# A change to a kernel

A Trainium2 kernel in raw Bass. Each change is traced through the code before it is run; then its result is given, and at the end why.

## The inputs

The reference program's inputs, by name, type and shape:

~~~text
x: float32 [2, 512, 128]
ctx_1024: float32 [2, 77, 128]
g_xattn: float32 [4]
g_ffn: float32 [4]
L0_xattn_Wq: float32 [128, 128]
L0_xattn_Wk: float32 [128, 128]
L0_xattn_Wv: float32 [128, 128]
L0_xattn_Wp: float32 [128, 128]
L0_xattn_focusing_factor: float32 []
L0_ffn_norm_weight: float32 [128]
L0_ffn_router_weight: float32 [16, 128]
L0_ffn_router_bias: float32 [16]
L0_ffn_fc1_weight: float32 [16, 512, 128]
L0_ffn_fc1_bias: float32 [16, 512]
L0_ffn_fc2_weight: float32 [16, 128, 512]
L0_ffn_fc2_bias: float32 [16, 128]
L1_xattn_Wq: float32 [128, 128]
L1_xattn_Wk: float32 [128, 128]
L1_xattn_Wv: float32 [128, 128]
L1_xattn_Wo: float32 [128, 128]
L1_xattn_pre_g: float32 [128]
L1_xattn_pre_b: float32 [128]
L1_xattn_ln_g: float32 [128]
L1_xattn_ln_b: float32 [128]
L1_ffn_Wq: float32 [128, 128]
L1_ffn_bq: float32 [128]
L1_ffn_Wk: float32 [128, 128]
L1_ffn_bk: float32 [128]
L1_ffn_Wv: float32 [128, 128]
L1_ffn_bv: float32 [128]
L1_ffn_Wo: float32 [128, 128]
L1_ffn_bo: float32 [128]
L1_ffn_Wg: float32 [128, 8]
L1_ffn_bg: float32 [8]
L1_ffn_W1: float32 [8, 128, 512]
L1_ffn_b1: float32 [8, 512]
L1_ffn_W2: float32 [8, 512, 128]
L1_ffn_b2: float32 [8, 128]
L1_ffn_g1: float32 [128]
L1_ffn_be1: float32 [128]
L1_ffn_g2: float32 [128]
L1_ffn_be2: float32 [128]
L2_xattn_W_q: float32 [128, 128]
L2_xattn_W_k: float32 [128, 128]
L2_xattn_W_v: float32 [128, 128]
L2_xattn_W_o: float32 [128, 128]
L2_xattn_b_o: float32 [128]
L2_ffn_router_w: float32 [128, 9]
L2_ffn_router_b: float32 [9]
L2_ffn_w1: float32 [8, 128, 512]
L2_ffn_w2: float32 [8, 512, 128]
L3_xattn_ln_gamma: float32 [128]
L3_xattn_ln_beta: float32 [128]
L3_xattn_w_q: float32 [128, 1024]
L3_xattn_w_kv: float32 [128, 2048]
L3_xattn_w_out: float32 [1024, 128]
L3_xattn_b_out: float32 [128]
L3_xattn_gate: float32 [1]
L3_ffn_w_router: float32 [128, 8]
L3_ffn_w1: float32 [8, 128, 512]
L3_ffn_b1: float32 [8, 512]
L3_ffn_w2: float32 [8, 512, 128]
L3_ffn_b2: float32 [8, 128]
~~~

## The kernel

This version passes the check below. Parts that the changes do not touch are left out, as marked.

~~~python
from contextlib import ExitStack
import numpy as np
import concourse.bass as bass
from concourse import mybir
F32 = mybir.dt.float32
BF16 = mybir.dt.bfloat16
U32 = mybir.dt.uint32
ALU = mybir.AluOpType
ACT = mybir.ActivationFunctionType
AX = mybir.AxisListType
P = 128
D = 128
B = 2
N = 512
T = B * N
NT = T // P
HT = NT // B
C = 77
F = 512
FC = F // P
SLOTS = 64
E0 = 16
E = 8
# ... lines 24 to 26 left out
RING = 6
# ... lines 28 to 32 left out
UPW = 2 * F + FC
BLOCKS = 15
ALL = B * BLOCKS
LATER = BLOCKS - E
LAST = 5
ROWS = BLOCKS * P + N
NEG = -3.0e38
W_PARTS = [("ctxT", B * C), ("L0_WqT", D), ("L0_WkT", D), ("L0_WvT", D), ("L0_WpT", D), ("L0_routerT", 32), ("router_b", 1),
           ("L1x_Wq", D), ("L1x_Wk", D), ("L1x_Wv", D), ("L1x_Wo", D),
           ("L1f_Wq", D), ("L1f_WqR", D), ("L1f_Wk", D), ("L1f_WkR", D), ("L1f_Wv", D), ("L1f_Wo", D),
           ("L1f_Wg", E), ("L2x_WqT", D), ("L2x_Wk", D), ("L2x_Wv", D), ("L2x_Wo", D), ("L2f_router", E + 1),
           ("L3x_wqT", 1024), ("L3x_wk", 1024), ("L3x_wv", 1024), ("L3x_wout", 1024), ("L3f_router", E),
           ("pre_g", 1), ("pre_b", 1), ("L3_gamma", 1), ("L3_beta", 1),
           ("norm_col", 1), ("bq", 1), ("bqR", 1), ("bk", 1), ("bkR", 1)]
R_PARTS = [("g_xattn", 4), ("g_ffn", 4), ("gate", 1), ("focus", 1), ("ln_g", D), ("ln_b", D),
           ("bv", D), ("bo", D), ("g1", D), ("be1", D), ("g2", D), ("be2", D), ("bg", E),
           ("L2_bo", D), ("L2_router_b", E + 1), ("b_out", D)]
C_PARTS = [("ident", P), ("mask16", 16), ("mask8", 8), ("mask2", 2), ("blocks", D), ("order8", 8), ("order9", 9),
           ("own16", 16), ("cos", N), ("sin", N), ("iota", SLOTS // 2), ("pairsel", PAIRS * P), ("earlier", P), ("same", P),
           ("tri", P // 2), ("ones16", P // 2), ("base8", E), ("over8", E), ("later", 7), ("spare", HT), ("last_id", LAST), ("count128", P), ("fills", 3)]
# ... lines 53 to 64 left out
def shape_constants():
# ... lines 66 to 82 left out
    put("cos", np.repeat(np.cos(emb).T, 16, 0))
    put("sin", np.repeat((np.sin(emb) * sign).T, 16, 0))
# ... lines 85 to 88 left out
    same = p[:, None] % 32 == p[None] % 32
    put("same", same)
    put("earlier", same & (p[:, None] // 32 < p[None] // 32))
# ... lines 92 to 99 left out
    put("base8", np.tile(P * np.arange(E), (P, 1)))
    put("over8", np.tile(P * (E - 1) - P * np.arange(E), (P, 1)))
# ... lines 102 to 104 left out
    put("last_id", P * (BLOCKS - LAST + np.arange(LAST)[None]) + p[:, None])
    put("spare", BLOCKS * P + P * np.arange(HT)[None] + p[:, None])
    return c
def build(nc, wpack, rpack, cpack, ones_in, ctx_rows, x_in, up0, up, b_l0, b2_l1, b2_l3, scratch, rows, out):
    with ExitStack() as ctx:
# ... lines 110 to 112 left out
        def sem(name):
            if name not in sems:
                sems[name] = ctx.enter_context(nc.semaphore(name))
            return sems[name]
# ... lines 117 to 121 left out
        B2 = sb("B2", [E, 2, D])
        RINGW = sb("RINGW", [P, RING, UPW])
        X = sb("X", [P, NT, D])
        XH = sb("XH", [P, NT, D])
        HTR = sb("HTR", [P, T])
        Y = sb("Y", [P, NT, D])
        YT = sb("YT", [P, T])
# ... lines 129 to 146 left out
        COMBT = sb("COMBT", [16, T])
# ... lines 148 to 155 left out
        PS = ctx.enter_context(nc.psum_tensor("PS", [P, 8, 512], F32))
# ... lines 157 to 162 left out
        def c(name, rows=P):
            at, n = C_AT[name]
            return Ct[0:rows, at:at + n]
# ... lines 166 to 182 left out
        QF = big(P, T).rearrange("p (t d) -> p t d", t=NT)
        QT = big(P, T)
        big_at[0] = 0
        LG, LW, ONESR = (big(P, T // 4) for _ in range(3))
        OVER, EVEN, OVERC, EVENC = (big(P, T // 4) for _ in range(4))
# ... lines 188 to 190 left out
        BOUND, TOTALS = big(P, 1), big(P, 2)
        S0 = big(P, NT * T, BF16).rearrange("p (t s) -> p t s", t=NT)
        S0T = big(P, PAIRS * T, BF16).rearrange("p (q t) -> p q t", q=PAIRS)
# ... lines 194 to 199 left out
        def cross_buffers(at, tiles_at, k, heads, chunks):
# ... lines 201 to 216 left out
            else:
                x["qc"] = big(P, T).rearrange("p (b n) -> p b n", b=B)
            return x
        CROSS = {1: cross_buffers(16592, 0, 1, 8, 1), 2: cross_buffers(FC * N * 2, 0, 2, 16, 1),
                 3: cross_buffers(FC * N * 2, 0, 3, 16, 8)}
        big_at[0] = 0
        QS = big(75, 16 * T, BF16).rearrange("p (h t) -> p h t", h=16)
        KS = big(75, 16 * T, BF16).rearrange("p (h t) -> p h t", h=16)
        VS = big(P, NT * 16 * 32).rearrange("p (t h d) -> p t h d", t=NT, h=16)
        flat_acc = ACC[:, :, :].rearrange("p t d -> p (t d)")
        PIE = [RINGW[:, j, 0:512].bitcast(BF16) for j in range(6)]
# ... lines 228 to 238 left out
        XT = [big(P, FC * P) for _ in range(2)]
        HBLK = [big(P, FC * P).rearrange("p (c s) -> p c s", c=FC) for _ in range(2)]
        YS = [YT[:, n * D:(n + 1) * D] for n in range(4)]
        XS1 = big_from(7000, P, BLOCKS * D).rearrange("p (n d) -> p n d", n=BLOCKS)
# ... lines 243 to 250 left out
        def rows_in(k, lo, hi):
            if k == 1:
                return XS1[:, lo:hi, :]
            return Y[:, lo:hi, :] if hi <= E else XS2[:, lo - E:hi - E, :]
        class Route:
            def __init__(self, b):
# ... lines 257 to 264 left out
                self.filled = a[:, 148:172].rearrange("p (e m) -> p e m", e=E)
                self.hot = HOT[b]
                self.expert = a[:, 116:123]
                self.expert_int = a[:, 124:131].bitcast(U32)
# ... lines 269 to 290 left out
        ROUTE = [Route(b) for b in range(B)]
        TRI, ONES16 = c("tri").bitcast(BF16), c("ones16").bitcast(BF16)
        ROUTE_AT = 15
        def group_of(g):
            return range(4 * (g % 4), min(4 * (g % 4) + 4, BLOCKS))
        def routed(k):
            return E + 1 if k == 2 else E
        def route(k, b):
            return B * (k - 1) + b
# ... lines 300 to 312 left out
        def turn_at(k, g):
            if k > 1 and g in LATER_TURN:
                return LATER_TURN[g]
            first = BLOCKS * (g // 4) + group_of(g).start
            before = BLOCKS * ((g - 1) // 4) + group_of(g - 1).start
# ... lines 318 to 320 left out
        def ring_slot(n):
            return (E0 + n) % RING
# ... lines 323 to 346 left out
        class Steps:
# ... lines 348 to 353 left out
            def settle(self, name):
                self.told[name] = self.told.get(name, 0) + 1
                self.eng.wait_ge(sem(name), self.told[name])
            def counted(self, name, n):
                self.told[name] += n
# ... lines 359 to 368 left out
        def _(sp):
# ... lines 370 to 380 left out
            def load_experts(lo, hi):
                for n in range(lo, hi):
                    if n >= RING:
                        sp.wait_ge(sem("expert_used"), n - RING + 1)
                    sp.dma_start(RINGW[:, n % RING, :], up0[n] if n < E0 else up[n - E0]).then_inc(sem(f"expert_loaded{n % RING}"), 16)
            load_experts(0, E0)
            for b in range(B):
                fill = up0.rearrange("e p n -> (e p) n")[0:ROWS * D // (2 * F), 0:2 * F]
                sp.dma_start(rows[b].rearrange("(r a) d -> r (a d)", a=2 * F // D), fill).then_inc(sem("rows_filled"), 16)
# ... lines 390 to 422 left out
            def load_block(n):
                k, b, i = n // ALL + 1, n % ALL // BLOCKS, n % BLOCKS
                if i < E:
                    src = up[E * (k - 1) + i]
                else:
                    if i == E:
                        sp.wait_ge(sem("experts_known"), route(k, b) + 1)
                    chosen = ROUTE[b].expert_int[0:1, i - E:i - E + 1]
                    src = up[sp.value_load(chosen, min_val=0, max_val=E - 1) + E * (k - 1)]
# ... lines 432 to 436 left out
                sp.dma_start(RINGW[:, r % RING, :], src).then_inc(sem(f"expert_loaded{r % RING}"), 16)
            def load_rows(k, b):
# ... lines 439 to 443 left out
                for n, (lo, hi) in enumerate(((0, 4), (4, 8), (8, BLOCKS))):
# ... lines 445 to 450 left out
            for k in (1, 2, 3):
                load_rows(k, 0)
                for i in range(ALL):
# ... lines 454 to 456 left out
                    if k == 3 and i == SPLIT_AT + 1:
                        sp.wait_ge(sem("slots_sent"), 1)
                        sp.dma_start(rows[1][BLOCKS * P:BLOCKS * P + 16, :].rearrange("r (p n) -> (r p) n", n=16), ROUTE[1].sent)\
                            .then_inc(sem("slots_stored"), 16)
                    if k == 3 and i == SPLIT_AT + 3:
                        sp.wait_ge(sem("slots_stored"), 16)
                        every = rows[1][BLOCKS * P:BLOCKS * P + 16, :].rearrange("(o r) p -> o (r p)", o=1)
# ... lines 464 to 467 left out
                    b, m = i // BLOCKS, i % BLOCKS
# ... lines 469 to 481 left out
        def _(pool):
# ... lines 483 to 518 left out
            def cross_setup(k, heads, chunks):
                x = CROSS[k]
                for ch in range(chunks):
                    hs = slice(2 * ch, 2 * ch + 2) if chunks > 1 else slice(0, heads)
                    n = hs.stop - hs.start
                    mask = c({2: "mask2", 8: "mask8", 16: "mask16"}[n])
                    pool.wait_ge(sem("x_kv_raw"), (k - 1) + ch // 3 + 1)
                    for b in range(B):
                        if k < 3:
                            nc.gpsimd.tensor_tensor(x["kt"][:, b, hs, :], bc(x["raw"][0][:, ch, b, :], n, 1), bc(mask, C, 2), ALU.mult)
                        units = [(hs.start // 8, hs)] if n == 2 else [(u, slice(8 * u, 8 * u + 8)) for u in range(heads // 8)]
                        for u, part in units:
                            m = part.stop - part.start
                            at = (part.start - 8 * u) * C
                            dst = x["vt"][ch % len(x["vt"])][:, b, u, at:at + m * C].rearrange("p (h k) -> p h k", h=m)
                            ins = nc.gpsimd.tensor_tensor(dst, bc(x["raw"][1][:, ch, b, :], m, 1),
# ... lines 535 to 558 left out
            def dispatch(k, b, t):
                for i in range(2):
                    at = bass.IndirectOffsetOnAxis(ap=ROUTE[b].slot_int[:, i, t:t + 1], axis=0)
                    nc.gpsimd.indirect_dma_start(rows[b], at, XH[:, HT * b + t, :], None).then_inc(sem(f"dispatched{b}"), 16)
            def dispatch_first(k):
                pool.wait_ge(sem("slots_known"), route(k, 0) + 1)
# ... lines 565 to 568 left out
            def dispatch_second(k):
                pool.wait_ge(sem("slots_known"), route(k, 1) + 1)
# ... lines 571 to 574 left out
            def stored(k, b):
                end = ALL * (k - 1) + BLOCKS * (b + 1) - (LAST if (k, b) == (3, 1) else 0)
                for n in range(end - 4, end):
                    pool.wait_ge(sem(f"block_stored{n % 4}"), 16 * (n // 4 + 1))
            def bring(k, b):
                slots = ROUTE[b].slot_int
                if (k, b) == (3, 1):
                    pool.wait_ge(sem("near_known"), 1)
                    slots = ROUTE[b].near_int
# ... lines 584 to 648 left out
        def _(act):
# ... lines 650 to 741 left out
            def half_exp(k, b):
                act.wait_ge(sem("router_shifted"), 1 + route(k, b) + 1)
# ... lines 744 to 790 left out
            for b in range(B):
                act.wait_ge(sem("l0_products"), L0_AT["logits"] + b + 1)
                quads = slice(64 * b, 64 * b + 64)
                nc.scalar.activation(LG[quads, :], PS[quads, b, 0:T // 4], ACT.Identity, bias=w("router_b")[quads, :])\
# ... lines 795 to 810 left out
            for q in range(PAIRS):
# ... lines 812 to 814 left out
                for j in range(2):
                    for ch in range(FC):
                        at = ch * P + j * SLOTS
                        bias = RINGW[:, (2 * q + j) % RING, 2 * F + ch:2 * F + ch + 1]
                        ins = nc.scalar.activation(HST[q % 2][:, ch, j * SLOTS:(j + 1) * SLOTS],
# ... lines 820 to 826 left out
            def blocks(k, func):
                base = ALL * (k - 1)
# ... lines 829 to 841 left out
                for n in range(ALL):
                    act.wait_ge(sem("block_hidden"), base + n + 1)
                    if k == 2:
                        ins = nc.scalar.activation(HBLK[n % 2].rearrange("p c s -> p (c s)"), PS[:, 1 + n % 2, :], func)
                    else:
                        for ch in range(FC):
                            ins = nc.scalar.activation(HBLK[n % 2][:, ch, :], PS[:, 1 + n % 2, ch * P:(ch + 1) * P], func,
                                                       bias=RINGW[:, ring_slot(base + n), 2 * F + ch:2 * F + ch + 1])
# ... lines 850 to 860 left out
                    if k in GATED and n - 1 in COMB_AT[k]:
                        b = COMB_AT[k].index(n - 1)
                        act.wait_ge(sem("comb_turned"), GATED[k] + b + 1)
                        nc.scalar.activation(COMBT[0:E, cols(b)], PS[0:E, 5, :], ACT.Copy).then_inc(sem("combt_ready"), 1)
# ... lines 865 to 920 left out
        def _(dve):
# ... lines 922 to 1038 left out
                focus_max(1 + b, P, HT)
            def focus_scales():
                focus_scale(0, C, B)
                for b in range(B):
                    focus_scale(1 + b, P, HT)
            count_larger(FALL[0][:, :], 8, c("order8"), focus_scales)
            keep(0, KF[:, :, :]).then_inc(sem("l0_k_ready"), 1)
            st.settle("l0_k_ready")
            for b in range(B):
                keep(1 + b, QF[:, half(b), :]).then_inc(sem("qf_ready"), 1)
                st.settle("qf_ready")
            for b in range(B):
                dve.wait_ge(sem("l0_products"), L0_AT["sums"] + b + 1)
                st.do(v.scalar_tensor_tensor(out=KVM[:, b, 0:D], in0=PS[:, 2 + b, 0:D], scalar=1.0 / N,
                                             in1=c("blocks"), op0=ALU.mult, op1=ALU.mult))
                st.do(v.tensor_scalar(SM[:, 24:25], PS[:, 2 + b, D:D + 1], 1.0 / C, None, ALU.mult))
                v.tensor_scalar(KVM[:, b, D:D + 16], c("own16"), SM[:, 24:25], None, ALU.mult)\
                    .then_inc(sem("l0_state_ready"), 1)
                st.settle("l0_state_ready")
            for b in range(B):
                dve.wait_ge(sem("l0_products"), L0_AT["y"] + b + 1)
                y = PS[:, 2 * b:2 * b + 2, :].rearrange("p k (j n) -> p (k j) n", n=256)
                z = RG[:, 0:64].rearrange("p (t h) -> p t h", t=HT)
                st.do(v.tensor_scalar(z, y[:, :, D:D + 16], 1e-6, None, ALU.add))
                st.do(v.reciprocal(z, z))
                v.tensor_tensor(Y[:, half(b), :].rearrange("p t (i h) -> p t i h", i=8),
                                y[:, :, 0:D].rearrange("p t (i h) -> p t i h", i=8), bc(z, 8, 2), ALU.mult)\
                    .then_inc(sem("y_ready"), 1)
                st.settle("y_ready")
            dve.wait_ge(sem("tg_ready"), 1)
            for b in range(B):
                dve.wait_ge(sem("l0_products"), L0_AT["o"] + b + 1)
                add_to_x(b, tiles(4 + b), 0)
                ln_stats(b, X)
            for b in range(B):
                ln_apply(b, X, B - 1 - b).then_inc(sem("xn_ready"), 1)
                st.settle("xn_ready")
            def router(k, n, src):
                gl = GL[:, :, 0:n]
                st.do(v.tensor_copy(GL.rearrange("p (q h) e -> p q h e", h=2), src))
                st.do(v.tensor_reduce(G1[:, :], gl, AX.X, ALU.max))
                v.tensor_tensor(gl, gl, bc(G1[:, :], n, 2), ALU.subtract).then_inc(sem("router_shifted"), 1)
                st.settle("router_shifted")
                dve.wait_ge(sem("router_exp"), k + 1)
                st.do(v.tensor_reduce(G1[:, :], GM[:, :, 0:n], AX.X, ALU.add))
                st.do(v.reciprocal(G1[:, :], G1[:, :]))
                st.do(v.tensor_tensor(GR[:, :, 0:n], GM[:, :, 0:n], bc(G1[:, :], n, 2), ALU.mult))
            rest_ready(dve)
            st.do(v.memset(ONESR[:, :], 1.0))
            st.do(v.memset(BOUND[:, :], 0.0))
            dve.wait_ge(sem("l0_logits_ready"), 2)
            src = LG
            for n in range(SLOTS // 8):
                top = TOP[:, 8 * n:8 * n + 8]
                st.do(v.max(top, src))
                if n < SLOTS // 8 - 1:
                    st.do(v.match_replace(LW, top, src, NEG))
                src = LW
            for q in range(4):
                ins = v.tensor_copy(TOPS.rearrange("e (n q i) -> e q n i", q=4, i=8)[:, q],
                                    TOP[32 * q:32 * q + E0, :].rearrange("e (n i) -> e n i", i=8))
            ins.then_inc(sem("lists_ready"), 1)
            st.settle("lists_ready")
            for n in range(SLOTS // 8):
                heads = TOPS[:, 0:32 * (n + 1)]
                st.do(v.max(M8[:, :], heads))
                if n < SLOTS // 8 - 1:
                    st.do(v.match_replace(heads, M8[:, :], heads, NEG))
            for q in range(4):
                ins = v.tensor_copy(BOUND[32 * q:32 * q + E0, :], M8[:, 7:8])
            st.do(ins)
            st.do(v.tensor_scalar(OVER, LG, BOUND[:, 0:1], None, ALU.is_gt))
            st.do(v.tensor_scalar(EVEN, LG, BOUND[:, 0:1], None, ALU.is_equal))
            st.do(v.tensor_tensor_scan(OVERC, ONESR, OVER, 0.0, ALU.mult, ALU.add))
            st.do(v.tensor_tensor_scan(EVENC, ONESR, EVEN, 0.0, ALU.mult, ALU.add))
            v.tensor_copy(TOTALS[:, 0:1], OVERC[:, T // 4 - 1:T // 4])
            v.tensor_copy(TOTALS[:, 1:2], EVENC[:, T // 4 - 1:T // 4]).then_inc(sem("totals_ready"), 1)
            dve.wait_ge(sem("totals_summed"), 1)
            st.do(v.scalar_tensor_tensor(out=OVER, in0=OVERC, scalar=PS[:, 3, 508:509], in1=OVER, op0=ALU.add, op1=ALU.mult))
            st.do(v.scalar_tensor_tensor(out=EVEN, in0=EVENC, scalar=PS[:, 3, 509:510], in1=EVEN, op0=ALU.add, op1=ALU.mult))
            st.do(v.tensor_tensor(EVEN, EVEN, OVER, ALU.add))
            v.scalar_tensor_tensor(out=LW, in0=EVEN, scalar=SLOTS + 0.5, in1=EVEN, op0=ALU.is_lt, op1=ALU.mult)\
                .then_inc(sem("places_ready"), 1)
            st.settle("places_ready")
            dve.wait_ge(sem("places_turned"), 1)
            places = PS[:, 3, 0:2 * P].rearrange("p (h q e) -> p q h e", h=2, q=4)[:, :, :, 0:E0]
            twice = TMP2[:, 0:NT * E0].bitcast(BF16).rearrange("p (t e j) -> p t e j", t=NT, j=2)
            for j in range(2):
                ins = v.tensor_copy(twice[:, :, :, j].rearrange("p (q h) e -> p q h e", h=2), places)
            st.do(ins)
            place = twice[:, :, :, 0]
            for t in range(NT):
                slots = c("iota").bitcast(BF16).rearrange("p (s j) -> p s j", j=2)
                v.tensor_tensor(S0[:, t, :].rearrange("p (e s j) -> p e s j", e=E0, j=2), bc(slots, E0, 1),
                                bc(twice[:, t], SLOTS // 2, 2), ALU.is_equal).then_inc(sem("slots_ready"), 1)
                st.settle("slots_ready")
            dve.wait_ge(sem("l0_logits_turned"), 1)
            router(0, E0, PS[:, 2, 0:2 * P].rearrange("p (h q e) -> p q h e", h=2, q=4)[:, :, :, 0:E0])
            st.do(v.scalar_tensor_tensor(out=GS[:, :, :], in0=place, scalar=0.0, in1=GR[:, :, :], op0=ALU.is_gt, op1=ALU.mult))
            st.do(v.tensor_reduce(G2[:, :], GS[:, :, :], AX.X, ALU.add))
            st.do(v.tensor_scalar(G2[:, :], G2[:, :], 1e-37, None, ALU.max))
            st.do(v.reciprocal(G2[:, :], G2[:, :]))
            st.do(v.tensor_tensor(GS[:, :, :], GS[:, :, :], bc(G2[:, :], E0, 2), ALU.mult))
            split3([WP[:, :, i, :] for i in range(3)], GS[:, :, :], GM[:, :, :]).then_inc(sem("shares_ready"), 1)
            st.settle("shares_ready")
            dve.wait_ge(sem("shares_gathered"), 1)
            both = TMP[:, 0:6 * PAIRS].rearrange("p (q i j) -> p q i j", q=PAIRS, j=2)
            own = c("mask2").unsqueeze(1).unsqueeze(1).to_broadcast([P, PAIRS, 3, 2])
            gathered = PS[:, 7, 0:6 * PAIRS].rearrange("p (q i j) -> p q i j", q=PAIRS, j=2)
            st.do(v.tensor_tensor(both, gathered, own, ALU.mult))
            st.do(v.tensor_reduce(GSL[:, :], both.rearrange("p q i j -> p q (i j)"), AX.X, ALU.add))
            for q in range(PAIRS):
                dve.wait_ge(sem("expert_used"), 2 * q + 2)
                st.do(v.tensor_scalar(TMP[:, 0:D], PS[:, 3 - q % 2, 0:D], GSL[:, q:q + 1], None, ALU.mult))
                split3([YP[:, q, i, :] for i in range(3)], TMP[:, 0:D], TMP2[:, 0:D]).then_inc(sem("yp_ready"), 1)
                st.settle("yp_ready")
            def next_apply(b):
                ln_apply(b, X).then_inc(sem("xh_ready"), 1)
                st.settle("xh_ready")
            def level0_out(b):
                dve.wait_ge(sem("scattered"), b + 1)
                add_to_x(b, tiles(4 + b), 4)
                ln_stats(b, X)
            level0_out(0)
            next_apply(0)
            def attended_bias(k, b):
                bias = r({2: "L2_bo", 3: "b_out"}[k])
                st.do(v.tensor_tensor(X[:, half(b), :], X[:, half(b), :], bc(bias, HT, 1), ALU.add))
            def cross_tiles(k, heads, tail, before):
                x = CROSS[k]
                per = heads // 8
                units = NT * per
                for s in range(units + 6):
                    if s >= 6 and (s - 5) % per == 0:
                        t = (s - 5) // per - 1
                        dve.wait_ge(sem("x_pv_done"), UNITS0[k] + per * (t + 1))
                        tail(t, PS[:, 7, 0:D])
                    if k > 1 and s == HALF_STEP:
                        ln_stats(0, X, True)
                        assert norms[0] == NORM_OF[k, 0]
                    if s < units:
                        a = x["sc"][s % 4][:, 0:UK].rearrange("p (n h k) -> p n h k", n=2, k=C)
                        raw = PS[:, 2 * (s % 2):2 * (s % 2) + 2, 0:4 * C].rearrange("p n (h k) -> p n h k", k=C)
                        ntop = NTOP[:, s % 2, :].rearrange("p (n h) -> p n h", h=4)
                        dve.wait_ge(sem("x_s_done"), UNITS0[k] + s + 1)
                        if s >= 4:
                            dve.wait_ge(sem("x_p_turned"), 2 * UNITS0[k] + 2 * (s - 3))
                        if k == 1:
                            st.do(v.tensor_scalar(a, raw, 1e4, -1e4, ALU.min, ALU.max))
                            raw = a
                        st.do(v.tensor_reduce(ntop, raw, AX.X, ALU.max, negate=True))
                        v.tensor_tensor(a[:, 0], raw[:, 0], bc(ntop[:, 0], C, 2), ALU.add).then_inc(sem("x_s_shifted"), 1)
                        st.settle("x_s_shifted")
                    if 1 <= s <= units:
                        u = s - 1
                        a = x["sc"][u % 4][:, 0:UK].rearrange("p (h k) -> p h k", k=C)
                        dve.wait_ge(sem("x_s_exp"), UNITS0[k] + u + 1)
                        if u >= 4:
# ... lines 1197 to 1225 left out
                    if k > 1 and s == units + 5:
                        ln_stats(1, X)
                        st.counted("xh_ready", B)
# ... lines 1229 to 1232 left out
            def route_shift(k, b):
                n = routed(k)
                gl, top = GL[:, half(b), 0:n], G1[:, half(b)]
                dve.wait_ge(sem("logits_done"), route(k, b) + 1)
# ... lines 1237 to 1243 left out
            def route_picks(k, b):
                ro, n = ROUTE[b], routed(k)
# ... lines 1246 to 1248 left out
                dve.wait_ge(sem("router_exp"), 1 + route(k, b) + 1)
# ... lines 1250 to 1260 left out
                v.tensor_tensor(ro.both, ro.hot[:, 0, :, 0:E], ro.hot[:, 1, :, 0:E], ALU.add).then_inc(sem("picked"), 1)
                st.settle("picked")
                if k == 2:
                    st.do(v.tensor_copy(GC[:, half(b), E:E + 1], c("spare").unsqueeze(2)))
            def route_gates(k, b):
                ro, n = ROUTE[b], routed(k)
# ... lines 1267 to 1278 left out
            def route_slots(k, b):
                ro, n = ROUTE[b], routed(k)
                table = GC[:, half(b), 0:n]
                gm = table[:, :, 0:E]
                dve.wait_ge(sem("ranked"), route(k, b) + 1)
                ranks = PS[:, route_bank(k, b), 64:64 + 5 * E].rearrange("p (t e) -> p t e", e=E)
                total, rank = ranks[:, HT, :], ranks[:, 0:HT, :]
                st.do(v.tensor_tensor(ro.filled, bc(total, 3, 2), bc(c("fills"), E, 1), ALU.is_gt))
# ... lines 1287 to 1293 left out
                own = TMP2[:, 2 * HT * (E + 1) * b:2 * HT * (E + 1) * b + 2 * HT * n].rearrange("p (i t e) -> p i t e", i=2, t=HT)
# ... lines 1295 to 1298 left out
                st.do(v.tensor_tensor(ro.passed, bc(ro.upto, LATER, 1), bc(c("later"), E, 2), ALU.is_le))
                st.do(v.tensor_reduce(ro.expert, ro.passed, AX.X, ALU.add))
                v.tensor_scalar(ro.expert_int, ro.expert, float(E - 1), None, ALU.min).then_inc(sem("experts_known"), 1)
                st.settle("experts_known")
            def place_ranks(k, b):
                ro = ROUTE[b]
                ranks = PS[:, route_bank(k, b), 64:64 + HT * E].rearrange("p (t e) -> p t e", e=E)[:, :, 0:HT]
                st.do(v.scalar_tensor_tensor(out=ro.placed, in0=ranks, scalar=1.0, in1=ro.both[:, :, 0:HT], op0=ALU.add, op1=ALU.mult))
            def place_rows(b, t):
                v.tensor_tensor(PLACED[t], bc(c("count128"), HT, 1), bc(ROUTE[b].placed[:, t, :], P, 2), ALU.is_equal)\
                    .then_inc(sem("rows_placed"), 1)
            def combine_tiles(k, b, tiles_of):
                ro = ROUTE[b]
# ... lines 1312 to 1332 left out
            def split_last():
                ro = ROUTE[1]
# ... lines 1335 to 1339 left out
                limit = float(P * (BLOCKS - LAST))
# ... lines 1341 to 1365 left out
            def blocks(k, after):
                base = ALL * (k - 1)
                for i in range(ALL):
                    n = base + i
# ... lines 1370 to 1379 left out
                    if i == RANK_AT[k]:
                        if k > 1:
                            dve.wait_ge(sem("ranked"), route(k, 1) + 1)
# ... lines 1383 to 1548 left out
        def _(pe):
# ... lines 1550 to 1565 left out
            def cross_kv(k, r, chunks, wk, wv, keys):
# ... lines 1567 to 1569 left out
                for ch in range(lo, hi):
                    at = (ch - lo) * B * C
                    mm(PS[:, 6, at:at + B * C], wk[:, ch * D:(ch + 1) * D], keys, start=True, stop=True)
                    ins = mm(PS[:, 7, at:at + B * C], wv[:, ch * D:(ch + 1) * D], w("ctxT"), start=True, stop=True)
                ins.then_inc(sem("x_kv_done"), 1)
            def cross_scored(k, r, wq):
# ... lines 1576 to 1583 left out
                for i in range(2):
# ... lines 1585 to 1589 left out
                    for ch in range(3 * r, min(3 * r + 3, 8)):
                        at = (ch - 3 * r) * B * C
                        ins = mm(PS[:, 6 + i, at:at + B * C], wq[rows, ch * D:(ch + 1) * D],
                                 x["raw"][0][rows, ch, :, :].rearrange("p b k -> p (b k)"), start=True, stop=True)
                ins.then_inc(sem("x_scored_done"), 1)
            def cross_vw(k, n, units, wo):
# ... lines 1596 to 1604 left out
                for i in range(UB):
# ... lines 1606 to 1610 left out
                    for pair in pairs:
                        ch = 4 * u + pair
                        ins = mm(out_i, x["vt"][ch % 2][:, b, u, i * P:(i + 1) * P], wo[:, ch * D:(ch + 1) * D],
# ... lines 1614 to 1676 left out
                    if s == TURN_STEP[k]:
                        turn(tm, 1, XH, "xh_ready", norms + 2, bank=6)
                    if k == 1 and s == QUERY_STEP:
                        turned(tm, 1)
                        query(1)
                    if k > 1 and s == HALF_STEP + 1:
                        turn(tm + 1, 0, XH, "xh_ready", norms + 3)
            def route_bank(k, b):
                return 1 if (k, b) == (1, 0) else 5 if k > 1 and b else 6
            def half_logits(k, b, m):
                turned(m, b)
                n = routed(k)
                for t in range(HT):
                    ins = mm(PS[:, route_bank(k, b), t * 16:t * 16 + n], tile_of(HTR, b, t), w(ROUTER[k]), start=True, stop=True)
                ins.then_inc(sem("logits_done"), 1)
            def half_ranks(k, b):
                pe.wait_ge(sem("picked"), route(k, b) + 1)
                both = ROUTE[b].both
                for t in range(HT + 1):
                    at = PS[:, route_bank(k, b), 64 + t * E:64 + (t + 1) * E]
                    for t2 in range(min(t + 1, HT)):
                        ins = mm(at, TRI if t2 == t else ONES16, both[:, t2, :], start=(t2 == 0), stop=(t2 == min(t, HT - 1)))
                ins.then_inc(sem("ranked"), 1)
            def blocks(k, m, norms, next_m=None, next_norm=None):
                base = ALL * (k - 1)
                def rows_turn(g):
                    b, at = g // 4, group_of(g)
                    if at.start in (0, 4, 8):
                        pe.wait_ge(sem(f"rows_loaded{b}_{at.start // 4}"), 16 * k)
                    if g:
                        pe.wait_ge(sem("rows_turned_ready"), 8 * (k - 1) + g)
                    for n, i in enumerate(at):
                        ins = tp(PS[:, 0, n * P:(n + 1) * P], rows_in(k, i, i + 1)[:, 0, :], ident)
                    ins.then_inc(sem("rows_turned"), 1)
                def direct_rows(b):
                    if b:
                        pe.wait_ge(sem("rows_turned_ready"), 8 * (k - 1) + 4 * b)
                    for half in range(2):
                        for t in range(HT):
                            pe.wait_ge(sem("rows_placed"), HT * placed(k, b) + t + 1)
                            places = PLACED[t][:, 2 * half:2 * half + 2, :].rearrange("p e r -> p (e r)")
                            ins = mm(PS[:, (0, 5)[half], 0:2 * P], XH[:, HT * b + t, :], places, start=(t == 0), stop=(t == HT - 1))
                        ins.then_inc(sem(("half_placed", "rows_turned")[half]), 1)
                def first(n):
                    b, i = n // BLOCKS, n % BLOCKS
                    g = 4 * b + i // 4
                    expert_ready(pe, E0 + base + n)
                    if k > 1 and i < 2:
                        pe.wait_ge(sem("half_ready"), placed(k, b) + 1)
                    else:
                        pe.wait_ge(sem("rows_turned_ready"), 8 * (k - 1) + g + 1)
                    if base + n >= 2:
                        pe.wait_ge(sem("block_gelu"), base + n - 1)
                    for ch in range(FC):
                        ins = mm(PS[:, 1 + n % 2, ch * P:(ch + 1) * P], RINGW[:, ring_slot(base + n), ch * P:(ch + 1) * P],
                                 XT[g % 2][:, (i % 4) * P:(i % 4 + 1) * P], start=True, stop=True)
                    ins.then_inc(sem("block_hidden"), 1)
                def second(n):
                    pe.wait_ge(sem("block_gelu"), base + n + 1)
                    if base + n >= 2:
                        pe.wait_ge(sem("block_copied"), base + n - 1)
                    for ch in range(FC):
                        ins = mm(PS[:, 3 + n % 2, 0:D], HBLK[n % 2][:, ch, :],
                                 RINGW[:, ring_slot(base + n), F + ch * D:F + (ch + 1) * D], start=(ch == 0), stop=(ch == FC - 1))
                    ins.then_inc(sem("block_out"), 1)
                def add_last(n):
                    j = n - (ALL - LAST)
                    pe.wait_ge(sem("last_placed"), j + 1)
                    pe.wait_ge(sem("block_copied"), base + n + 1)
                    for t in range(HT):
                        ins = mm(PS[:, 7, t * D:(t + 1) * D], SL[:, j, t * P:(t + 1) * P], YS[(base + n) % 4],
                                 start=(j == 0 and t == 0), stop=(j == LAST - 1 and t == HT - 1))
                    ins.then_inc(sem("last_added"), 1)
                if k == 1:
                    rows_turn(0)
                else:
                    direct_rows(0)
                first(0)
                for n in range(ALL):
                    if n + 1 < ALL:
                        first(n + 1)
                    second(n)
                    if k == 3 and n - 1 >= ALL - LAST:
                        add_last(n - 1)
                    for g in range(1, 8):
                        if n == turn_at(k, g):
                            if k > 1 and g == 4:
                                direct_rows(1)
                            else:
                                rows_turn(g)
                    if n == TURN_AT[k]:
                        turn(m, 1, XH, "xh_ready", norms)
                    if n == LOGITS_AT[k]:
                        half_logits(k, 1, m)
                    if n == RANK_AT[k]:
                        half_ranks(k, 1)
                    if k in GATED and n in COMB_AT[k]:
                        b = COMB_AT[k].index(n)
                        pe.wait_ge(sem("gates_dense"), GATED[k] + b + 1)
                        if b:
                            pe.wait_ge(sem("bias_added"), GATED[k] + b)
                        else:
                            pe.wait_ge(sem("slots_known"), route(k, 1) + 1)
                        for t in range(HT):
                            ins = tp(PS[0:E, 5, t * P:(t + 1) * P], GC[:, HT * b + t, 0:E], ident)
                        ins.then_inc(sem("comb_turned"), 1)
                    if k in GATED and n - 2 in COMB_AT[k]:
                        b = COMB_AT[k].index(n - 2)
                        pe.wait_ge(sem("combt_ready"), GATED[k] + b + 1)
                        for t in range(HT):
                            ins = mm(PS[:, 5, t * D:(t + 1) * D], COMBT[0:E, (HT * b + t) * P:(HT * b + t + 1) * P],
                                     B2[:, 0 if k == 1 else 1, :], start=True, stop=True)
                        ins.then_inc(sem("moe_bias"), 1)
                    if k < 3 and n in PREPARE_AT[k]:
                        if k == 1 and n == PREPARE_AT[k][0]:
                            pe.wait_ge(sem("slots_known"), route(k, 1) + 1)
                        wk, wv = (("L2x_Wk", "L2x_Wv"), ("L3x_wk", "L3x_wv"))[k - 1]
                        cross_kv(k + 1, PREPARE_AT[k].index(n), 1 if k == 1 else 8, w(wk), w(wv), w("ctxT"))
                    if k < 3 and n in SCORED_AT[k]:
                        cross_scored(k + 1, SCORED_AT[k].index(n), w(("L2x_WqT", "L3x_wqT")[k - 1]))
                    if k < 3 and n in VW_AT[k]:
                        cross_vw(k + 1, VW_AT[k].index(n), 2, w(("L2x_Wo", "L3x_wout")[k - 1]))
                    if k < 3 and n == NEXT_AT[k]:
                        pe.wait_ge(sem("x_vw_ready"), VW0[k + 1] + 4)
                        turn(next_m, 0, XH, "xh_ready", next_norm)
                if k == 3:
                    add_last(ALL - 1)
            for b in range(B):
                ct = w("ctxT")[:, b * C:(b + 1) * C]
                mm(PS[0:C, 0, b * D:(b + 1) * D], ct, w("L0_WkT"), start=True, stop=True)
                ins = mm(PS[0:C, 1, b * D:(b + 1) * D], ct, w("L0_WvT"), start=True, stop=True)
            ins.then_inc(sem("l0_products"), 1)
            for b in range(B):
                turn(0, b, XH, "xh_ready", b + 1)
            for b in range(B):
                turned(0, b)
                for j in range(HT):
                    ins = mm(PS[:, 4 + b, j * P:(j + 1) * P], tile_of(HTR, b, j), w("L0_WqT"), start=True, stop=True)
                ins.then_inc(sem("l0_products"), 1)
            pe.wait_ge(sem("l0_k_ready"), 1)
            for b in range(B):
                mm(PS[:, 2 + b, 0:D + 1], KF[:, b, :], VA[:, b, 0:D + 1], start=True, stop=True).then_inc(sem("l0_products"), 1)
            for b in range(B):
                turn(1, b, QF, "qf_ready", b + 1)
            for b in range(B):
                turned(1, b)
                pe.wait_ge(sem("l0_state_ready"), 2)
                for j in range(HT):
                    ins = mm(PS[:, 2 * b + j // 2, (j % 2) * 256:(j % 2) * 256 + D + 16], tile_of(QT, b, j), KVM[:, b, :],
                             start=True, stop=True)
                ins.then_inc(sem("l0_products"), 1)
            for b in range(B):
                turn(2, b, Y, "y_ready", b + 1)
            for b in range(B):
                turned(2, b)
                for j in range(HT):
                    ins = mm(PS[:, 4 + b, j * P:(j + 1) * P], tile_of(YT, b, j), w("L0_WpT"), start=True, stop=True)
                ins.then_inc(sem("l0_products"), 1)
            rest_ready(pe)
            for b in range(B):
                turn(3, b, XH, "xn_ready", b + 1)
            for b in range(B):
                turned(3, b)
                for q in (2 * b, 2 * b + 1):
                    ins = mm(PS[32 * q:32 * q + 32, b, 0:T // 4], w("L0_routerT"), HTR[:, q * T // 4:(q + 1) * T // 4],
                             start=True, stop=True)
                ins.then_inc(sem("l0_products"), 1)
            pe.wait_ge(sem("l0_logits_ready"), 2)
            for h in range(2):
                ins = tp(PS[:, 2, h * P:(h + 1) * P], LG[:, h * P:(h + 1) * P], ident)
            ins.then_inc(sem("l0_logits_turned"), 1)
            pe.wait_ge(sem("ctx_normed"), 1)
            for b in range(B):
                ins = tp(PS[:, 5, b * C:(b + 1) * C], CTXH[:, b, :], ident[0:C, 0:C])
            ins.then_inc(sem("ctx_turned"), 1)
            pe.wait_ge(sem("ctxn_ready"), 1)
            cross_kv(1, 0, 1, w("L1x_Wk"), w("L1x_Wv"), CTXN[:, :])
            pe.wait_ge(sem("lists_ready"), 1)
            keep_busy(0, 12)
            pe.wait_ge(sem("totals_ready"), 1)
            mm(PS[:, 3, 508:510], c("earlier"), TOTALS, start=True, stop=False)
            mm(PS[:, 3, 509:510], c("same"), TOTALS[:, 0:1], start=False, stop=True).then_inc(sem("totals_summed"), 1)
            keep_busy(0, 3)
            pe.wait_ge(sem("places_ready"), 1)
            for h in range(2):
                ins = tp(PS[:, 3, h * P:(h + 1) * P], LW[:, h * P:(h + 1) * P], ident)
            ins.then_inc(sem("places_turned"), 1)
            keep_busy(0, 1)
            pe.wait_ge(sem("xp_ready"), 1)
            for t in range(NT):
                pe.wait_ge(sem("slots_ready"), t + 1)
                for n in range(2):
                    for i in range(3):
                        ins = mm(PS[:, 4 + n, :], XP[:, t, i, :], S0[:, t, cols(n)], start=(t == 0 and i == 0),
                                 stop=(t == NT - 1 and i == 2))
                    if t == NT - 1:
                        ins.then_inc(sem("gathered"), 1)
            pe.wait_ge(sem("idb_ready"), 1)
            pe.wait_ge(sem("gathered_ready"), 2)
            def slots_turn(q):
                if q >= 2:
                    pe.wait_ge(sem("slots_turned_ready"), q - 1)
                for t in range(NT):
                    ins = tp(PS[:, 4 + q % 2, :].bitcast(BF16)[:, t * P:(t + 1) * P], S0[:, t, q * P:(q + 1) * P], IDB[:, :])
                ins.then_inc(sem("slots_turned"), 1)
            def hidden0(q):
                for j in range(2):
                    n = 2 * q + j
                    expert_ready(pe, n)
                    for ch in range(FC):
                        at = ch * P + j * SLOTS
                        ins = mm(PS[:, q % 2, at:at + SLOTS], RINGW[:, n % RING, ch * P:(ch + 1) * P],
                                 XET[:, n * SLOTS:(n + 1) * SLOTS], start=True, stop=True)
                ins.then_inc(sem("l0_hidden"), 1)
            def second0(q):
                y = 3 - q % 2
                pe.wait_ge(sem("l0_hidden_ready"), q + 1)
                if q >= 2:
                    pe.wait_ge(sem("yp_ready"), q - 1)
                sel = c("pairsel", E0)[:, q * P:(q + 1) * P]
                mm(PS[:, y, 0:D], sel, B0[:, 0:D], start=True, stop=False)
                for ch in range(FC):
                    for j in range(2):
                        n = 2 * q + j
                        ins = mm(PS[64 * j:64 * j + 64, y, 0:D], HST[q % 2][:, ch, j * SLOTS:(j + 1) * SLOTS],
                                 RINGW[:, n % RING, F + ch * D:F + (ch + 1) * D], start=False, stop=(ch == FC - 1))
                ins.then_inc(sem("expert_used"), 2)
            def gather_shares():
                pe.wait_ge(sem("shares_ready"), 1)
                pe.wait_ge(sem("x_kv_raw"), 1)
                for q in range(PAIRS):
                    for t in range(NT):
                        ins = mm(PS[:, 7, 6 * q:6 * q + 6], S0[:, t, q * P:(q + 1) * P], WP[:, t, :, 2 * q:2 * q + 2],
                                 start=(t == 0), stop=(t == NT - 1))
                ins.then_inc(sem("shares_gathered"), 1)
            hidden0(0)
            for q in range(PAIRS):
                if q + 1 < PAIRS:
                    if q >= 1:
                        pe.wait_ge(sem("l0_hidden_ready"), q)
                    hidden0(q + 1)
                slots_turn(q)
                second0(q)
                if q == 1:
                    gather_shares()
                if 0 <= q - VALUES_AT < B:
                    cross_vw(1, q - VALUES_AT, 1, ident)
            pe.wait_ge(sem("slots_turned_ready"), PAIRS)
# ... lines 1925 to 2064 left out
def kernel(**inputs):
# ... lines 2066 to 2074 left out
    parts = {
        "L0_WqT": a["L0_xattn_Wq"].T[:, order], "L0_WkT": a["L0_xattn_Wk"].T[:, order], "L0_WvT": a["L0_xattn_Wv"].T[:, order],
        "L0_WpT": a["L0_xattn_Wp"].T[order], "L0_routerT": np.pad(a["L0_ffn_router_weight"].T, ((0, 0), (0, 16))),
# ... lines 2078 to 2081 left out
        "L2x_WqT": a["L2_xattn_W_q"].T, "L2x_Wk": a["L2_xattn_W_k"], "L2x_Wv": a["L2_xattn_W_v"], "L2x_Wo": a["L2_xattn_W_o"],
        "L2f_router": a["L2_ffn_router_w"],
        "L3x_wqT": chunked(a["L3_xattn_w_q"].T), "L3x_wk": a["L3_xattn_w_kv"][:, :1024], "L3x_wv": a["L3_xattn_w_kv"][:, 1024:],
# ... lines 2085 to 2089 left out
        "ctxT": a["ctx_1024"].reshape(B * C, D).T,
# ... lines 2091 to 2098 left out
    def experts(w1, w2, b1):
        n = w1.shape[0]
        second = w2.reshape(n, FC, P, D).transpose(0, 2, 1, 3).reshape(n, P, FC * D)
        return np.concatenate([w1, second, b1.reshape(n, FC, P).transpose(0, 2, 1)], 2)
    arrays = {
# ... lines 2104 to 2106 left out
        "ones": np.full((3, 16 * T // 2), 0x3F803F80, np.uint32).view(np.float32),
# ... lines 2108 to 2111 left out
        "up": np.concatenate([experts(a["L1_ffn_W1"], a["L1_ffn_W2"], a["L1_ffn_b1"]),
                              experts(a["L2_ffn_w1"], a["L2_ffn_w2"], np.zeros((E, F), np.float32)),
# ... lines 2114 to 2121 left out
    scratch = nc.dram_tensor("scratch", (2, 72 * 16, T), BF16).ap()
# ... lines 2123 to 2127 left out
~~~

## The check

Each version is built for the chip and then run in the instruction-level simulator with its race detector on. The run must end, and the outputs must be finite and agree with the reference within bounds. A version can fail by a data race, a semaphore race, a deadlock, NaN or inf, wrong values, a read of memory that it has not written, or a refusal by the build. The simulator fills memory that was never written with NaN and refuses most reads of bytes that still belong to an earlier tile.

## Change 1, to the kernel above

~~~diff
--- before.py
+++ after.py
@@ -1735,9 +1735,14 @@
                     pe.wait_ge(sem("block_gelu"), base + n + 1)
                     if base + n >= 2:
                         pe.wait_ge(sem("block_copied"), base + n - 1)
+                    b, i = n // BLOCKS, n % BLOCKS
+                    chosen = ring_slot(base + n)
+                    if i >= E:
+                        pe.wait_ge(sem("experts_known"), route(k, b) + 1)
+                        chosen = pe.value_load(ROUTE[b].expert_int[0:1, i - E:i - E + 1], min_val=0, max_val=5)
                     for ch in range(FC):
                         ins = mm(PS[:, 3 + n % 2, 0:D], HBLK[n % 2][:, ch, :],
-                                 RINGW[:, ring_slot(base + n), F + ch * D:F + (ch + 1) * D], start=(ch == 0), stop=(ch == FC - 1))
+                                 RINGW[:, chosen, F + ch * D:F + (ch + 1) * D], start=(ch == 0), stop=(ch == FC - 1))
                     ins.then_inc(sem("block_out"), 1)
                 def add_last(n):
                     j = n - (ALL - LAST)
~~~

### Trace

1. One hunk, in `second(n)` of the PE's `blocks`. It computes `b, i`; for `i >= E` it waits on `experts_known` and loads `expert_int[0:1, i - E]` into a PE register with bounds 0..5. The index of the right operand, `RINGW[:, chosen, F + ch*D : ...]`, becomes that register instead of `ring_slot(base + n)`. Semaphore `experts_known`, buffers `ROUTE[b].expert_int` and RINGW [128, 6, 1028]; output banks 3 and 4 are unchanged.

2. Trips with `i < E`: k=1, n=0 gives `chosen = ring_slot(0) = 16 % 6 = 4`, the old value. n=7 gives 23 % 6 = 5. These are untouched.

3. Could the new wait hang? `load_block` already waits for `experts_known` at `i == E` with `route(k, b) + 1`: 1 for (1,0), 6 for (3,1). PE's `first(8)` calls `expert_ready(pe, E0 + base + n)`, for a load issued after that wait, and `first(8)` precedes `second(8)` on PE. The new wait therefore asks for something already reached; no cycle is added. Its producer is `v.tensor_scalar(ro.expert_int, ...).then_inc(sem("experts_known"), 1)`, so the value is written before PE loads it.

4. Is the operand legal? Its shape remains [128, 128] of F32, in SBUF, as the moving operand. SP already uses the same `value_load` on the same [1,1] view for a DRAM index. Nothing printed refuses a register offset on PE.

5. What does the register hold? `ro.expert` counts how many `upto` totals a later block has passed, and `expert_int` clamps it to `E - 1` = 7. It is an expert id, 0..7. SP uses it properly as a row of `up` and puts that row in slot `r % RING`, `r = E0 + base + n`. The slot and the expert id are unrelated numbers. For k=1, n=8, r=24 and the loaded slot is 0; n=9 has slot 1; n=10 slot 2; n=14 slot 0.

6. Which slots does PE know to be loaded? The order is `first(n + 1)` and then `second(n)`, so before `second(8)` PE has been told of r=24 and r=25: slots 0 and 1. Before `second(10)` it knows of r=26 and r=27: slots 2 and 3. Before `second(12)`: slots 4 and 5. The remaining slots hold loads further ahead, whose `expert_loaded{slot}` PE has not yet awaited for that round.

7. Does something else order a read of such a slot? Take id 5 at n=10. Slot 5 had r=23 (n=7); its next tenant is r=29 (n=13), and the ring can refill it once n=7 is used. `first(13)`, which awaits r=29, follows `second(12)`. The SP DMA that writes `RINGW[:, 5, :]` and the matmul of `second(10)` that reads it therefore have no semaphore between them. The exact release wait of SP is in left-out lines, but in a ring that prefetches it can only follow the use of r=23. The Trainium skill's DMA page says that the full completion increment is what shows that the data has landed. This is an unordered pair.

8. Is it met on every routing? Ids 0 at n=8, 2 at n=9 and 3 at n=10 would fall in known slots, reading mostly another expert's second matrix. With seven extra blocks and nondecreasing ids, staying in the moving window throughout is impossible: for k=1, b=0 it would need 2 or 3 at n=10 and then 0 or 1 at n=14.

9. The bound: unused extra blocks clamp to 7, and experts 6 and 7 can also overflow. That exceeds `max_val=5`, and slot 6 or 7 lies past RINGW's six slots. What the load does with a value over its bound is not shown; it is either a stop or a read beyond the buffer. This is a rival failure, met at the first such id.

10. Even without these, `first(n)` takes W1 from the right slot and `second(n)` can take W2 from a different expert's block, so occupied extra blocks can give wrong sums.

11. Weighing: no path to correct results is left. The unordered reads of a slot that SP's DMA is refilling come in the middle extra blocks, generally before the trailing ids of 7; an out-of-bounds stop is next, wrong values last. The forecast is a data race on RINGW.

Verdict before the run: it fails with a data race (chance of passing: 2 in 100).

### Result

The version failed with a data race.

~~~text
RaceCondition: Single-core race (core 0)
WRITE(RINGW) without proper synchronization with prior op READ(RINGW) which is PE instruction #1381, but this WRITE is only synchronized with PE instructions through #1369. The current op is SDMA packets on HWDGE queue of SP (qSPDynamicHW) engines 0,1,2,3,4,5,6,7,8,9,10,11,12,13,14,15 (#88 on engine 0).
Prior Instruction I-7957 :  PE Matmult out=[dt.float32@PS_set+2048:[[4096, 128], [1, 128]]] in=[dt.float32@RINGW_set:R[PE_tmp_7955][[6168, 128], [1, 128]], dt.float32@BIG_set+2560:[[22528, 128], [1, 128]]] start_tensor_calc=True stop_tensor_calc=False tile_size=(128, 128) tile_position=(0, 0) 
Current Instruction I-289 :  SP DMACopy out=[dt.float32@RINGW_set:[[6168, 128], [1, 1028]], R64[SP_bcreg0_lo:SP_bcreg0_hi]] in=[dt.float32@up_set:R[SP_tmp_287][[1028, 128], [1, 1028]], R64[SP_bcreg0_lo:SP_bcreg0_hi]] queue=qSPDynamicHW mode=Copy oob_is_err=True cce_op=AluOpType.bypass single_packet=False ant_dge_precooked=True  update:S[expert_loaded0]+=16
~~~

## Why change 1 failed

Another version passed the same check. Against the failing version (the hunks that bear on the fault; 4 others are left out):

~~~diff
--- before.py
+++ after.py
@@ -1735,14 +1735,9 @@
                     pe.wait_ge(sem("block_gelu"), base + n + 1)
                     if base + n >= 2:
                         pe.wait_ge(sem("block_copied"), base + n - 1)
-                    b, i = n // BLOCKS, n % BLOCKS
-                    chosen = ring_slot(base + n)
-                    if i >= E:
-                        pe.wait_ge(sem("experts_known"), route(k, b) + 1)
-                        chosen = pe.value_load(ROUTE[b].expert_int[0:1, i - E:i - E + 1], min_val=0, max_val=5)
                     for ch in range(FC):
                         ins = mm(PS[:, 3 + n % 2, 0:D], HBLK[n % 2][:, ch, :],
-                                 RINGW[:, chosen, F + ch * D:F + (ch + 1) * D], start=(ch == 0), stop=(ch == FC - 1))
+                                 RINGW[:, ring_slot(base + n), F + ch * D:F + (ch + 1) * D], start=(ch == 0), stop=(ch == FC - 1))
                     ins.then_inc(sem("block_out"), 1)
                 def add_last(n):
                     j = n - (ALL - LAST)
~~~

`second(n)` takes its slot from `pe.value_load(ROUTE[b].expert_int[0:1, i - E:i - E + 1], ...)`. That value is an expert id, SP's row of `up`; a slot is `ring_slot(base + n)`, with loads going to `r % RING`.

The message names the pair: a PE matmul, #1381, reading `R[PE_tmp_7955]` of RINGW, and an SP DMA that increments `expert_loaded0`, hence writes slot 0. The DMA is ordered with PE only through #1369. `PS_set+2048` is bank 4, so n is odd. Likely n = 9 of a level: its own slot is 1 (16 + 9 = 25), while slot 0 belonged to n = 8 (24) and is refilled by n = 14 (30), a block with a register source, as printed. A release earned by n = 8 covers nothing that n = 9 reads there. The release wait itself is in left-out lines.

The printed hunk restores `ring_slot(base + n)`, so each block reads the slot whose reuse follows that block. This is a cure.

The rule comes from the message and the code: a slot may be refilled only after all its readers. A chip could be harmed: no wait holds the DMA off the read. Chip not run.

The trace in hindsight. The forecast was right. Step 7 decided it, with step 5's fact that id and slot are unrelated.

Step 7 is false in "`first(13)`, which awaits r=29, follows `second(12)`": the loop issues `first(n + 1)` before `second(n)`, so `first(13)` precedes `second(12)`; it still follows `second(10)`, so the conclusion stands. Its pair, slot 5 at n = 10, was an example; the reported refill is of slot 0. Step 6 is too wide in saying that the remaining slots hold loads further ahead: a slot outside PE's window may still hold its earlier load, and in the reported pair the read is the prior op and the refill comes after it.

Step 7 rested on left-out release lines, as it said; the message confirms that the write is ordered only with earlier PE work. The ids 6 and 7 past slot 5 (step 9) and the wrong second matrix (step 10) are not settled, the race came first; the passing version has neither, since its `second(n)` loads no id on PE.

To carry over. When a ring-buffer index is replaced by a loaded value, check that the value names a slot rather than the source row, and that the refill's release wait covers the new reader of whichever slot it can select.
